# A change to a kernel

A Trainium2 kernel in Tile for eight cores. Each change is traced through the code before it is run; then its result is given, and at the end why.

## The inputs

From the reference program:

~~~python
kernel_name = 'mk_sandwich_d1_jaxref_r8_28b76e'
_drawn_inputs = setup_float32
def setup_float32(seed: int=0):
    np.random.seed(seed)
    _w = jnp.asarray
    def _L0_attn_setup():
        import jax, jax.numpy as jnp
        import numpy as np
        N_HEAD = 32
        ROPE_BASE = 10000.0
        def _rope_cos_sin(T, n_elem, dtype):
            theta = 1.0 / ROPE_BASE ** (jnp.arange(0, n_elem, 2, dtype=dtype) / n_elem)
            seq_idx = jnp.arange(T, dtype=dtype)
            idx_theta = jnp.outer(seq_idx, theta)
            idx_theta2 = jnp.concatenate([idx_theta, idx_theta], axis=-1)
            return (jnp.cos(idx_theta2), jnp.sin(idx_theta2))
        def _apply_rope(x, cos, sin):
            d2 = x.shape[-1] // 2
            rot = jnp.concatenate([-x[..., d2:], x[..., :d2]], axis=-1)
            return x * cos + rot * sin
        key = jax.random.key(0)
        k1, k2, k3, k4 = jax.random.split(key, 4)
        B, T, C = (1, 256, 512)
        s_in = 1.0 / np.sqrt(C)
        return {'x': jax.random.normal(k1, (B, T, C), jnp.float32), 'w_attn': jax.random.normal(k2, (3 * C, C), jnp.float32) * s_in, 'w_proj': jax.random.normal(k3, (C, C), jnp.float32) * s_in, 'adapter_wte': jax.random.normal(k4, (10, C), jnp.float32), 'gating': jnp.ones((1,), jnp.float32)}
    _L0_attn_in = _L0_attn_setup()
    def _L0_ffn_setup():
        import jax, jax.numpy as jnp
        import numpy as np
        D = 512
        F = 1376
        B, S = (4, 256)
        key = jax.random.key(0)
        k_x, k_g, k_u, k_d = jax.random.split(key, 4)
        scale = 0.02
        return {'x': jax.random.normal(k_x, (B, S, D), dtype=jnp.float32), 'W_gate': jax.random.normal(k_g, (F, D), dtype=jnp.float32) * scale, 'W_up': jax.random.normal(k_u, (F, D), dtype=jnp.float32) * scale, 'W_down': jax.random.normal(k_d, (D, F), dtype=jnp.float32) * scale}
    _L0_ffn_in = _L0_ffn_setup()
    _d = {'L0_attn_x': _L0_attn_in['x'], 'L0_attn_w_attn': _L0_attn_in['w_attn'], 'L0_attn_w_proj': _L0_attn_in['w_proj'], 'L0_attn_adapter_wte': _L0_attn_in['adapter_wte'], 'L0_attn_gating': _L0_attn_in['gating'], 'L0_ffn_W_gate': _L0_ffn_in['W_gate'], 'L0_ffn_W_up': _L0_ffn_in['W_up'], 'L0_ffn_W_down': _L0_ffn_in['W_down']}
    _x0 = _d['L0_attn_x']
    _d['L0_attn_x'] = jax.random.normal(jax.random.fold_in(jax.random.key(0), 1), (2, 1024, 512), dtype=_x0.dtype)
    del _x0
    return _d
def setup_float32(seed=0):
    import zlib
    import numpy as np
    out = dict(_drawn_inputs(seed))
    spreads = {}
    factors = {}
    for name, (base, spread) in spreads.items():
        noise = np.random.default_rng([zlib.crc32(name.encode()), seed]).standard_normal(out[name].shape)
        drawn = base * np.exp(spread * noise) if base else spread * noise
        out[name] = jnp.asarray(drawn.astype(out[name].dtype))
    for name, factor in factors.items():
        out[name] = (out[name] * factor).astype(out[name].dtype)
    return out
def setup_inputs():
    return {k: jnp.asarray(v).astype(jnp.bfloat16) for k, v in setup_float32(0).items()}
~~~

## The kernel

This version passes the check below.

~~~python
from contextlib import ExitStack
import numpy as np
import ml_dtypes
import concourse.bass as bass
from concourse import mybir
BF = mybir.dt.bfloat16
F32 = mybir.dt.float32
ACTF = mybir.ActivationFunctionType
ALU = mybir.AluOpType
AX = mybir.AxisListType
T = 1024
C = 512
HD = 16
NH = 8
AT = 10
FH = 688
EXCH = [(0, 512), (512, 512)]
GQ = 256
def input_shard_spec():
    return {
        "L0_attn_w_proj": (("core_a", "core_b", "hbm"), None),
        "L0_ffn_W_gate": ("core_a", ("core_b", "hbm")),
        "L0_ffn_W_up": ("core_a", ("core_b", "hbm")),
        "L0_ffn_W_down": (("core_a", "core_b", "hbm"), None),
    }
def _constants():
    bf = ml_dtypes.bfloat16
    theta = 1.0 / 10000.0 ** (np.arange(0, HD, 2, dtype=np.float32) / HD)
    ang = np.outer(np.arange(T, dtype=np.float32), theta)
    ang = np.concatenate([ang, ang], axis=1).T
    cos = np.tile(np.cos(ang), (NH, 1)).astype(bf)
    sin = np.tile(np.sin(ang), (NH, 1)).astype(bf)
    rot = np.zeros((128, 128), np.float32)
    for h in range(NH):
        for d in range(8):
            rot[h * HD + d + 8, h * HD + d] = -1.0
            rot[h * HD + d, h * HD + d + 8] = 1.0
    p = np.arange(128)
    pos = p // HD
    head = 4 * (pos // 2 % 2) + 2 * (pos // 4) + pos % 2
    small = np.zeros((128, 32), np.float32)
    for m in range(4):
        small[:, 24 + m] = pos % 4 == m
    for h in range(NH):
        small[:, 8 + h] = head == h
        small[:80, 16 + h] = p[:80] // AT == h
    small[:, 2] = 1e-5
    small[:, 3] = -0.5
    sq = np.concatenate([np.eye(128), rot], axis=1).astype(bf)
    return np.concatenate([cos, sin], axis=1), sq, small
def kernel(tc, ins, outs):
    nc = tc.nc
    pid = nc.partition_id()
    batch = pid // 4
    hg = pid % 4
    trig_np, sq_np, small_np = _constants()
    trig_d = nc.inline_tensor(trig_np, name="trig")
    sq_d = nc.inline_tensor(sq_np, name="sqc")
    small_d = nc.inline_tensor(small_np, name="smallc")
    x = ins["L0_attn_x"]
    w_attn = ins["L0_attn_w_attn"]
    w_proj = ins["L0_attn_w_proj"]
    wte = ins["L0_attn_adapter_wte"]
    gating = ins["L0_attn_gating"]
    Wg = ins["L0_ffn_W_gate"]
    Wu = ins["L0_ffn_W_up"]
    Wd = ins["L0_ffn_W_down"]
    out = outs[0]
    groups = [list(range(8))]
    V, G, A, PE = nc.vector, nc.gpsimd, nc.scalar, nc.tensor
    ET = mybir.EngineType
    st = ExitStack()
    with st:
        cst = st.enter_context(tc.sbuf_pool(name="cst", bufs=1))
        wk = st.enter_context(tc.sbuf_pool(name="wk", bufs=2))
        pS = st.enter_context(tc.psum_pool(name="pS", bufs=2))
        pY = st.enter_context(tc.psum_pool(name="pY", bufs=1))
        pM = st.enter_context(tc.psum_pool(name="pM", bufs=3))
        st.enter_context(tc.manual_schedule(engines={ET.PE, ET.Activation, ET.DVE, ET.SP, ET.Pool}))
        def ctile(shape, dt, name):
            return cst.tile(shape, dt, name=name)
        xres = [ctile([128, C], BF, f"xres{e}") for e in range(2)]
        def load_x(e, eng):
            eng.dma_start(out=xres[e][:], in_=x[:, bass.ds(pid * 64 + 512 * e, 64), :])
        def load_w(i, eng):
            rows = w_attn[bass.ds(hg * 128 + i * C, 128), :]
            eng.dma_start(out=wat[:, i, :], in_=rows)
        sq = ctile([128, 256], BF, "sq")
        small = ctile([128, 32], F32, "small")
        wat = ctile([128, 3, C], BF, "wat")
        trig = ctile([128, 2, T], BF, "trig")
        trig_src = trig_d[:, :].rearrange("p (a t) -> p a t", a=2)
        wte8 = ctile([80, C], BF, "wte8")
        gt = ctile([80, 1], BF, "gt")
        wpn = ctile([64, C], BF, "wpn")
        wdn = ctile([64, 2 * FH], BF, "wdn")
        wdl = ctile([64, 96], BF, "wdl")
        wgu = ctile([128, 2, 6, 128], BF, "wgu")
        load_x(0, nc.sync)
        nc.scalar.dma_start(out=sq[:], in_=sq_d[:, :])
        load_w(0, nc.scalar)
        load_x(1, nc.sync)
        load_w(1, nc.scalar)
        load_w(2, nc.sync)
        nc.gpsimd.dma_start(out=small[:], in_=small_d[:, :])
        nc.scalar.dma_start(out=trig[:, :, 0:512], in_=trig_src[:, :, 0:512])
        nc.sync.dma_start(out=wpn[:], in_=w_proj[:, :])
        nc.sync.dma_start(out=wdn[:], in_=Wd[:, :])
        nc.sync.dma_start(out=wdl[:].rearrange("p (a f) -> p a f", a=2),
                          in_=Wd[:, :].rearrange("p (a f) -> p a f", a=2)[:, :, 640:688])
        for i, w in enumerate((Wg, Wu)):
            nc.sync.dma_start(out=wgu[:, i, 0:5, :], in_=w[0:640, :].rearrange("(t p) c -> p t c", p=128))
            nc.sync.dma_start(out=wgu[0:48, i, 5, :], in_=w[640:688, :])
        nc.sync.dma_start(out=trig[:, :, 512:T], in_=trig_src[:, :, 512:T])
        nc.gpsimd.dma_start(out=wte8[:], in_=wte[None, :, :].broadcast_to([NH, AT, C]))
        nc.gpsimd.dma_start(out=gt[:], in_=gating[None, :].broadcast_to([80, 1]))
        xTr = [ctile([128, 8, 4, 64], BF, f"xTr{e}") for e in range(2)]
        wpdall = ctile([128, 8, 15, 64], BF, "wpdall")
        wgall = ctile([128, 8, 2, FH], BF, "wgall")
        rcs = [ctile([128, 8, nq // 8], BF, f"rc{e}") for e, (q0, nq) in enumerate(EXCH)]
        oalls = [[ctile([128, 8, C], BF, "oall0")], [ctile([128, 8, 256], BF, f"oall1{k}") for k in range(2)]]
        shared = [t[:] for t in xTr + [wpdall, wgall] + rcs + oalls[0] + oalls[1]]
        cx = st.enter_context(tc.collective(replica_groups=groups, shared_outs=shared, sems=len(shared)))
        sems = dict(zip([ap.tensor.name for ap in shared], cx.sems))
        incs = {}
        def send(dst, dst_ap, src, **pattern):
            k = dst[:].tensor.name
            incs[k] = cx.remote_dma_broadcast_einops(dst_ap, src, remote_sem=sems[k], **pattern)
        def arrive(dst):
            k = dst[:].tensor.name
            cx.wait_inc(sems[k], incs[k], acquire=[dst[:]])
        A2A = dict(rearrange="R p (S t) -> S p R t")
        AG = dict(repeat="R p f -> S p R f")
        ident = sq[:, 0:128]
        rotT = sq[:, 128:256]
        mhalf = small[:, 3:4]
        wm = ctile([128, 256], BF, "wm")
        V.memset(wm[:], 0.0)
        avb = ctile([80, NH, HD + 1], BF, "avb")
        G.memset(avb[:], 0.0)
        zero = wm[:, 0:128]
        va = ctile([128, 8, NH, 32], BF, "va")
        G.memset(va[:], 1.0)
        wpd = ctile([128, 15, 64], BF, "wpd")
        V.memset(wpd[96:128, 14, :], 0.0)
        junk = ctile([128, 8], BF, "junk")
        A.activation(junk[:], wm[:, 0:8], ACTF.Exp)
        ps = pM.tile([128, 256], F32, name="ps_warm", tag="m")
        for i in range(20):
            PE.matmul(ps[:], wm[:, 0:128], wm[:], start=True, stop=True)
        ycur = {0: pY.tile([128, 2, 256], F32, name="y")}
        started = set()
        def warm(k):
            if ycur:
                ((g, y),) = ycur.items()
            else:
                g, y = None, pY.tile([128, 2, 256], F32, name="y")
            for i in range(k):
                PE.matmul(y[:, 0, :], zero, wm[:], start=g not in started, stop=True, skip_group_check=True)
        def rstd_of(rs, var, n, p=128):
            V.tensor_scalar(rs, var, 1e-5, None, ALU.add)
            G.tensor_tensor(rs, rs, mhalf[0:p, :].broadcast_to([p, n]), ALU.pow)
        waT = ctile([128, 3, 4, 128], BF, "waT")
        def attn_weight(i):
            ps = pM.tile([128, 4, 128], BF, name="ps_wa", tag="m")
            for cc in range(4):
                o = ps[:, cc, :]
                if i < 2:
                    o = o.rearrange("p (r h e) -> p h r e", r=2, h=2)
                PE.transpose(o, wat[:, i, cc * 128:(cc + 1) * 128], ident)
            A.copy(waT[:, i, :, :], ps[:])
        xTs = [ctile([128, 2, 4, 4, 64], BF, f"xTs{e}") for e in range(2)]
        qk = ctile([128, 2, T], BF, "qk")
        kT = ctile([128, 4, T], BF, "kT")
        def stat_rows(src, n):
            s6 = wk.tile([128, 6], F32, name="s6", bufs=4)
            mv = wk.tile([128, 2], F32, name="mvt", bufs=4)
            rs = wk.tile([128, 1], F32, name="rst", bufs=4)
            V.bn_stats(s6[0:n, :], src)
            V.bn_aggr(mv[0:n, :], s6[0:n, :])
            rstd_of(rs[0:n, :], mv[0:n, 1:2], 1, n)
            return mv, rs
        def tokens(e, mv, rs):
            xn = wk.tile([128, C], BF, name="xn")
            V.tensor_scalar(xn[:], xres[e][:], mv[:, 0:1], rs[:], ALU.subtract, ALU.mult)
            for b in range(2):
                ps = pM.tile([128, 4, 64], BF, name="ps_xt", tag="m")
                for cc in range(4):
                    PE.transpose(ps[:, cc, :], xn[64 * b:64 * b + 64, cc * 128:(cc + 1) * 128],
                                 ident[64 * b:64 * b + 64, 64 * b:64 * b + 64])
                (A.copy if b else V.tensor_copy)(
                    xTs[e][:, b, :, :, :], ps[:, None, :, :].broadcast_to([128, 4, 4, 64]))
            send(xTr[e], xTr[e][:].rearrange("p r a t -> p r (a t)"), xTs[e][:].rearrange("p b s a t -> p (b s a t)"),
                 **A2A)
        def quarter(qt, act=False):
            copy = A.copy if act else V.tensor_copy
            xr, r0 = xTr[qt // 2], 4 * (qt % 2)
            sl = slice(qt * 256, qt * 256 + 256)
            ps = pM.tile([128, 2, 256], F32, name="ps_qk", tag="m")
            for i in range(2):
                for cc in range(4):
                    PE.matmul(ps[:, i, :], waT[:, i, cc, :], xr[:, r0:r0 + 4, cc, :], start=cc == 0, stop=cc == 3)
                if i == 0 and not act:
                    yield
            yield
            raw = wk.tile([128, 2, 256], BF, name="raw")
            copy(raw[:], ps[:])
            t1 = wk.tile([128, 2, 256], BF, name="t1")
            t2 = wk.tile([128, 2, 256], BF, name="t2")
            V.tensor_tensor(t1[:], raw[:], trig[:, 0:1, sl].broadcast_to([128, 2, 256]), ALU.mult)
            yield
            ps = pM.tile([128, 2, 256], F32, name="ps_rot", tag="m")
            PE.matmul(ps[:].rearrange("p i t -> p (i t)"), rotT, raw[:].rearrange("p i t -> p (i t)"), start=True,
                      stop=True)
            yield
            V.tensor_tensor(t2[:], ps[:], trig[:, 1:2, sl].broadcast_to([128, 2, 256]), ALU.mult)
            V.tensor_tensor(qk[:, :, sl], t1[:], t2[:], ALU.add)
            for m in range(4):
                V.tensor_scalar(kT[:, m, sl], qk[:, 1, sl], small[:, 24 + m:25 + m], None, ALU.mult)
            yield
            ps = pM.tile([128, 2, NH, HD], F32, name="ps_v", tag="m")
            for t in range(2):
                for cc in range(4):
                    for b in range(2):
                        PE.matmul(ps[64 * b:64 * b + 64, t, :, :], xr[:, r0 + 2 * t + b, cc, :], waT[:, 2, cc, :],
                                  start=cc == 0, stop=cc == 3)
            yield
            copy(va[:, qt * 2:qt * 2 + 2, :, 0:HD], ps[:])
            yield
        akb = ctile([128, NH, AT], BF, "akb")
        def adapter():
            wteT = ctile([128, 4, 80], BF, "wteT")
            ps = pM.tile([128, 4, 80], BF, name="ps_wte", tag="m")
            for cc in range(4):
                PE.transpose(ps[:, cc, :], wte8[:, cc * 128:(cc + 1) * 128], ident[0:80, 0:80])
            A.copy(wteT[:], ps[:])
            yield
            hmg = ctile([80, NH], F32, "hmg")
            V.tensor_scalar(hmg[:], small[0:80, 16:24], gt[:], None, ALU.mult)
            V.tensor_copy(avb[:, :, HD], small[0:80, 16:24])
            ps = pM.tile([128, 512], F32, name="ps_ak", tag="m")
            for cc in range(4):
                PE.matmul(ps[:, 0:AT], waT[:, 1, cc, :], wteT[:, cc, 0:AT], start=cc == 0, stop=cc == 3)
            V.tensor_tensor(akb[:], ps[:, None, 0:AT].broadcast_to([128, NH, AT]),
                            small[:, 8:16].unsqueeze(2).broadcast_to([128, NH, AT]), ALU.mult)
            ps = pM.tile([128, 512], F32, name="ps_av", tag="m")
            for cc in range(4):
                PE.matmul(ps[0:80, 0:128], wteT[:, cc, :], waT[:, 2, cc, :], start=cc == 0, stop=cc == 3)
            V.tensor_tensor(avb[:, :, 0:HD], ps[0:80, 0:128].rearrange("p (h d) -> p h d", h=NH),
                            hmg[:].unsqueeze(2).broadcast_to([80, NH, HD]), ALU.mult)
            yield
        wgT = ctile([128, 2, FH], BF, "wgT")
        wgl = ctile([128, 4, 2, 2, 48], BF, "wgl")
        def chunk_in(c):
            if c < 10:
                f0 = (c // 5) * FH + (c % 5) * 128
                return wdn[:, f0:f0 + 128]
            return wdl[:]
        def wpd_part():
            ps = pM.tile([128, 16, 64], BF, name="ps_wpd", tag="m")
            for cc in range(4):
                PE.transpose(ps[:, cc, :], wpn[:, cc * 128:(cc + 1) * 128], ident[0:64, 0:64])
            for c in range(11):
                np_ = 128 if c < 10 else 96
                PE.transpose(ps[0:np_, 4 + c, :], chunk_in(c), ident[0:64, 0:64])
            V.tensor_copy(wpd[:, 0:14, :], ps[:, 0:14, :])
            V.tensor_copy(wpd[0:96, 14, :], ps[0:96, 14, :])
            send(wpdall, wpdall[:].rearrange("p r a b -> p r (a b)"), wpd[:].rearrange("p a b -> p (a b)"), **AG)
        def wgu_part():
            for i in range(2):
                ps = pM.tile([128, FH], BF, name="ps_wg", tag="m")
                for c in range(6):
                    k = 128 if c < 5 else 48
                    PE.transpose(ps[:, c * 128:c * 128 + k], wgu[0:k, i, c, :], ident[0:k, 0:k])
                yield
                V.tensor_copy(wgT[:, i, :], ps[:])
            send(wgall, wgall[:].rearrange("p r a b -> p r (a b)"), wgT[:].rearrange("p a b -> p (a b)"), **AG)
            yield
        def ffn_arrive():
            arrive(wpdall)
            arrive(wgall)
            G.tensor_copy(wgl[:].rearrange("p g u b f -> p (g u) b f"),
                          wgall[:, :, :, 640:688].rearrange("p (b g) u f -> p (g u) b f", b=2))
        yTs = [ctile([128, nq], BF, f"yT{e}") for e, (q0, nq) in enumerate(EXCH)]
        def width(g, j):
            return GQ if j <= 2 * g else 128
        def scores(g, j, hf):
            n = width(g, j)
            qs = g * GQ + GQ - n
            s = pS.tile([128, 2, 2, 256], F32, name="s")
            for eo in range(2):
                for r in range(2):
                    rr = 64 * r
                    PE.matmul(s[:, r, eo, 0:n], kT[rr:rr + 64, 2 * hf + eo, j * 128:(j + 1) * 128],
                              qk[rr:rr + 64, 0, qs:qs + n], start=eo == 0, stop=True, skip_group_check=True)
            return s
        def expo(g, j, hf, s):
            n = width(g, j)
            pt = wk.tile([128, 4, 256], BF, name="pt", bufs=6)
            A.activation(pt[:, :, 0:n], s[:, :, :, 0:n].rearrange("p a b n -> p (a b) n"), ACTF.Exp, scale=0.25)
            if j >= 2 * g:
                d = pt[:, :, 0:128]
                G.affine_select(d, d, pattern=[[0, 4], [1, 128]], compare_op=ALU.is_ge, fill=0.0, base=0,
                                channel_multiplier=-1)
            return pt
        def adapter_part(g):
            sa = pM.tile([128, 512], F32, name="sa", tag="m")
            PE.matmul(sa[0:80, 0:GQ], akb[:], qk[:, 0, g * GQ:g * GQ + GQ], start=True, stop=True)
            pa = wk.tile([80, GQ], BF, name="pa")
            A.activation(pa[:], sa[0:80, 0:GQ], ACTF.Exp, scale=float(1.0 / np.sqrt(C)))
            yield
            ya = pM.tile([128, 2, NH, HD + 1], F32, name="ya", tag="m")
            for u in range(2):
                PE.matmul(ya[:, u, :, :].rearrange("p h d -> p (h d)"), pa[:, u * 128:u * 128 + 128],
                          avb[:].rearrange("p h d -> p (h d)"), start=u == 0, stop=True, skip_group_check=True)
            yield
            rda = wk.tile([128, 2, NH], F32, name="rda")
            V.reciprocal(rda[:], ya[:, :, :, HD])
            V.tensor_tensor(yad[g][:].rearrange("p u h d -> p (u h) d"),
                            ya[:, :, :, 0:HD].rearrange("p u h d -> p (u h) d"),
                            rda[:].rearrange("p u h -> p (u h)").unsqueeze(2).broadcast_to([128, 2 * NH, HD]),
                            ALU.mult)
            yield
        def av(g, j, hf, pt):
            n = width(g, j)
            if g not in ycur:
                ycur[g] = pY.tile([128, 2, GQ], F32, name="y")
            y = ycur[g]
            started.add(g)
            for r in range(4):
                PE.matmul(y[32 * r:32 * r + 32, hf, GQ - n:GQ], va[:, j, 4 * hf + r, :], pt[:, r, 0:n],
                          start=j == 0 and hf == 0, stop=True, skip_group_check=True)
        yraw, yad = {}, {}
        def finish_y(g):
            q0 = g * GQ
            if g < 3:
                yield 1
            raw = yraw.pop(g)
            yp = pM.tile([128, 2, NH, 32], BF, name="yp", tag="m")
            for u in range(2):
                for hf in range(2):
                    PE.transpose(yp[:, u, 4 * hf:4 * hf + 4, :].rearrange("p r d -> p (r d)"),
                                 raw[:, hf, u * 128:u * 128 + 128], ident)
            rd = wk.tile([128, 2, NH], F32, name="rd")
            yy = wk.tile([128, 2, NH, HD], BF, name="yy")
            V.reciprocal(rd[:], yp[:, :, :, HD])
            V.tensor_tensor(yy[:].rearrange("p u h d -> p (u h) d"),
                            yp[:, :, :, 0:HD].rearrange("p u h d -> p (u h) d"),
                            rd[:].rearrange("p u h -> p (u h)").unsqueeze(2).broadcast_to([128, 2 * NH, HD]),
                            ALU.mult)
            V.tensor_tensor(yy[:], yy[:], yad.pop(g)[:], ALU.add)
            if g == 3:
                warm(10)
            yield 1
            ps = pM.tile([128, 2, 128], BF, name="ps_yt", tag="m")
            for u in range(2):
                PE.transpose(ps[:, u, :], yy[:, u, :, :].rearrange("p h d -> p (h d)"), ident)
            for e, (e0, nq) in enumerate(EXCH):
                if e0 <= q0 < e0 + nq:
                    V.tensor_copy(yTs[e][:, q0 - e0:q0 - e0 + GQ], ps[:].rearrange("p u n -> p (u n)"))
                    if q0 + GQ == e0 + nq:
                        send(rcs[e], rcs[e][:], yTs[e][:], **A2A)
                        if g == 3:
                            warm(8)
                        tails.append(layer_tail(e))
            yield
        prog = {}
        def layer_tail(e):
            q0, nq = EXCH[e]
            t = nq // 8
            n = 2 * t
            fin = e == 1
            if not fin:
                yield 2
                ffn_arrive()
            arrive(rcs[e])
            rc = rcs[e]
            ps = pM.tile([128, 512], F32, name="ps_pr", tag="m")
            for cc in range(4):
                for b in range(2):
                    PE.matmul(ps[b * t:(b + 1) * t, :], rc[:, 4 * b + cc, :], wpdall[:, :, cc, :],
                              start=cc == 0, stop=cc == 3)
            mv, rs = stat_rows(ps[0:n, :], n)
            yield 1
            x1 = wk.tile([128, C], F32, name="x1")
            V.scalar_tensor_tensor(x1[:], ps[:], rs[:], xres[e][:], ALU.mult, ALU.add)
            shift = wk.tile([128, 1], F32, name="shift")
            V.tensor_tensor(shift[:], mv[:, 0:1], rs[:], ALU.mult)
            mv, rs = stat_rows(x1[0:n, :], n)
            yield 1
            if fin:
                warm(20)
            x1s = wk.tile([128, C], F32, name="x1s")
            G.tensor_tensor(x1s[:], x1[:], shift[:].broadcast_to([128, C]), ALU.subtract)
            xm = wk.tile([128, C], BF, name="xm")
            V.tensor_scalar(xm[0:n, :], x1[0:n, :], mv[0:n, 0:1], rs[0:n, :], ALU.subtract, ALU.mult)
            yield 1
            if not fin:
                yield 1
            ps = pM.tile([128, 4, 128], BF, name="ps_xt2", tag="m")
            for cc in range(4):
                PE.transpose(ps[:, cc, 0:n], xm[0:n, cc * 128:(cc + 1) * 128], ident[0:n, 0:n])
            x2T = wk.tile([128, 4, 128], BF, name="x2T")
            V.tensor_copy(x2T[:, :, 0:n], ps[:, :, 0:n])
            if fin:
                warm(5)
            yield 1
            hT = wk.tile([128, 11, 128], BF, name="hT")
            def gate_up(c0, ps, gus=(0, 1)):
                ncn = min(2, 11 - c0)
                np_ = 128 if c0 < 10 else 96
                for gu in gus:
                    for ci in range(ncn):
                        c = c0 + ci
                        for cc in range(4):
                            if c < 10:
                                f0 = (c % 5) * 128
                                lhs = wgall[:, cc + 4 * (c // 5), gu, f0:f0 + 128]
                            else:
                                lhs = wgl[:, cc, gu, :, :].rearrange("p b f -> p (b f)")
                            PE.matmul(ps[0:np_, gu, ci, 0:n], lhs, x2T[:, cc, 0:n], start=cc == 0, stop=cc == 3)
            def silu(c0, ps):
                ncn = min(2, 11 - c0)
                np_ = 128 if c0 < 10 else 96
                sg = wk.tile([128, 2, 128], F32, name="sg")
                A.activation(sg[0:np_, 0:ncn, 0:n], ps[0:np_, 0, 0:ncn, 0:n], ACTF.Silu)
                V.tensor_tensor(hT[0:np_, c0:c0 + ncn, 0:n], sg[0:np_, 0:ncn, 0:n], ps[0:np_, 1, 0:ncn, 0:n], ALU.mult)
            def silu_act(c0, ps):
                ncn = min(2, 11 - c0)
                np_ = 128 if c0 < 10 else 96
                th = wk.tile([128, 2, 128], BF, name="th")
                A.activation(th[0:np_, 0:ncn, 0:n], ps[0:np_, 0, 0:ncn, 0:n], ACTF.Tanh, scale=0.5)
                return th
            def silu_dve(c0, ps, th):
                ncn = min(2, 11 - c0)
                np_ = 128 if c0 < 10 else 96
                sg = wk.tile([128, 2, 128], F32, name="sg")
                V.scalar_tensor_tensor(sg[0:np_, 0:ncn, 0:n], th[0:np_, 0:ncn, 0:n], 1.0, ps[0:np_, 0, 0:ncn, 0:n],
                                       ALU.add, ALU.mult)
                V.scalar_tensor_tensor(hT[0:np_, c0:c0 + ncn, 0:n], sg[0:np_, 0:ncn, 0:n], 0.5,
                                       ps[0:np_, 1, 0:ncn, 0:n], ALU.mult, ALU.mult)
            def down(c0, ps):
                for c in range(c0, min(11, c0 + 2)):
                    np_ = 128 if c < 10 else 96
                    PE.matmul(ps[0:n, :], hT[0:np_, c, 0:n], wpdall[0:np_, :, 4 + c, :], start=c == 0, stop=c == 10)
            def gu_tile():
                return pM.tile([128, 2, 2, 128], F32, name="ps_gu", tag="m")
            if fin:
                pd = pY.tile([128, 512], F32, name="y")
                for c0 in range(0, 14, 2):
                    if c0 < 11:
                        pg = gu_tile()
                        gate_up(c0, pg)
                        silu(c0, pg)
                    if c0 >= 4:
                        down(c0 - 4, pd)
                    yield
                down(10, pd)
                ps = pd
            else:
                old = None
                for c0 in range(0, 11, 2):
                    pg = gu_tile()
                    gate_up(c0, pg, (0,))
                    if old:
                        silu_dve(*old)
                    yield
                    gate_up(c0, pg, (1,))
                    old = (c0, pg, silu_act(c0, pg))
                    yield
                silu_dve(*old)
                yield
                ps = pM.tile([128, 512], F32, name="ps_dn", tag="m")
                for c0 in range(0, 11, 2):
                    down(c0, ps)
                    prog[e] = "down" if c0 < 10 else "done"
                    yield
            mv, rs = stat_rows(ps[0:n, :], n)
            yield
            fn = wk.tile([128, C], F32, name="fn")
            ot = ctile([n, C], BF, f"ot{e}")
            cuts = [(0, 256), (256, 512)] if fin else [(0, 512)]
            for k, (c0, c1) in enumerate(cuts):
                V.tensor_scalar(fn[:, c0:c1], ps[:, c0:c1], mv[:, 0:1], rs[:], ALU.subtract, ALU.mult)
                V.tensor_tensor(ot[:, c0:c1], fn[:, c0:c1], x1s[:, c0:c1], ALU.add)
                send(oalls[e][k], oalls[e][k][:], ot[:, c0:c1], **AG)
            yield 3
            for k, (c0, c1) in enumerate(cuts):
                arrive(oalls[e][k])
                for b in range(2):
                    nc.sync.dma_start(out=out[b, q0:q0 + nq, c0:c1].rearrange("(s i) c -> i s c", s=8),
                                      in_=oalls[e][k][b * t:(b + 1) * t, :, :])
            yield
        mv0, rs0 = stat_rows(xres[0][:], 128)
        attn_weight(0)
        mv1, rs1 = stat_rows(xres[1][:], 128)
        warm(6)
        tokens(0, mv0, rs0)
        attn_weight(1)
        warm(4)
        tokens(1, mv1, rs1)
        attn_weight(2)
        wpd_part()
        ada = adapter()
        next(ada)
        warm(4)
        arrive(xTr[0])
        qa, qb = quarter(0, True), quarter(1, True)
        for q in (qa, qb, qa, qa, qa, qb, qb, qa):
            next(q)
        chunks = [(g, j, hf) for g in range(4) for j in range(2 * g + 2) for hf in range(2)]
        first = {g: chunks.index((g, 0, 0)) for g in range(4)}
        last = {g: max(i for i, c in enumerate(chunks) if c[0] == g) for g in range(4)}
        ready = {0, 1}
        def rest():
            arrive(xTr[1])
            yield from wgu_part()
            for qt in range(2, 4):
                yield from quarter(qt)
                ready.add(qt)
        adq, fins, tails, base = [], [], [], [rest()]
        now = [0]
        held = {}
        def step(q):
            while q:
                if held.get(id(q[0]), 0) > now[0]:
                    return False
                try:
                    held[id(q[0])] = now[0] + (next(q[0]) or 0)
                    return True
                except StopIteration:
                    held.pop(id(q.pop(0)), None)
            return False
        def begin(g):
            yraw[g] = wk.tile([128, 2, GQ], BF, name="yraw")
            yad[g] = wk.tile([128, 2, NH, HD], BF, name="yad")
            adq.append(adapter_part(g))
        def ahead(i):
            if i >= len(chunks):
                return
            g = chunks[i][0]
            if i == first[g] and g:
                while g not in ready:
                    step(base)
                begin(g)
            ss[i] = scores(*chunks[i])
        def late(k):
            if k < 0:
                return
            g, j, hf = chunks[k]
            av(g, j, hf, pts.pop(k))
            if k == last[g]:
                V.tensor_copy(yraw[g][:], ycur.pop(g)[:])
                fins.append(finish_y(g))
        def first_tasks():
            next(ada)
            begin(0)
            yield
            next(qa)
            next(qb)
            next(qb)
            yield
            next(qb)
            yield
        ss, pts = {}, {}
        base.insert(0, first_tasks())
        ahead(0)
        pts[0] = expo(*chunks[0], ss.pop(0))
        for i in range(0, len(chunks) + 2, 2):
            ahead(i + 1)
            for k in (i, i + 1):
                if k and k < len(chunks):
                    pts[k] = expo(*chunks[k], ss.pop(k))
            late(i - 2)
            late(i - 1)
            if i == 0:
                step(base)
            step(adq)
            done = step(fins)
            done = step(tails) or step(base) or done
            done = step(base) or step(tails) or done
            if ycur and (i < 8 or not done):
                warm(5 if i == 0 else 3 if i < 8 else 1)
            ahead(i + 2)
            now[0] += 1
        def drain(q, k=99):
            while k and step(q):
                now[0] += 4
                k -= 1
        now[0] += 4
        drain(fins)
        last_tail = [tails.pop()]
        while prog.get(0) is None:
            drain(tails, 1)
        drain(last_tail, 1)
        while prog[0] != "done":
            drain(tails, 1)
        drain(last_tail, 1)
        drain(tails, 1)
        drain(last_tail, 2)
        drain(tails, 1)
        drain(last_tail, 3)
        while tails or last_tail:
            drain(tails, 1)
            drain(last_tail, 1)
~~~

## The check

Each version is built for the chip and then run in the instruction-level simulator with its race detector on. The run must end, and the outputs must be finite and agree with the reference within bounds. A version can fail by a data race, a semaphore race, a deadlock, NaN or inf, wrong values, a read of memory that it has not written, or a refusal by the build. The simulator fills memory that was never written with NaN and refuses most reads of bytes that still belong to an earlier tile. Tile gives a tile its slot at its first write; tiles of one tag take their slots in the order in which the code first writes them, while other ready work may be reordered; a deadlock over slots is found when the kernel is built.

## Change 1, to the kernel above

~~~diff
--- before.py
+++ after.py
@@ -16,6 +16,7 @@
 FH = 688
 EXCH = [(0, 512), (512, 512)]
 GQ = 256
+SAFE = 300.0
 def input_shard_spec():
     return {
         "L0_attn_w_proj": (("core_a", "core_b", "hbm"), None),
@@ -171,6 +172,7 @@
             A.copy(waT[:, i, :, :], ps[:])
         xTs = [ctile([128, 2, 4, 4, 64], BF, f"xTs{e}") for e in range(2)]
         qk = ctile([128, 2, T], BF, "qk")
+        mqk = ctile([128, 2, 5], F32, "mqk")
         kT = ctile([128, 4, T], BF, "kT")
         def stat_rows(src, n):
             s6 = wk.tile([128, 6], F32, name="s6", bufs=4)
@@ -217,6 +219,7 @@
             V.tensor_tensor(qk[:, :, sl], t1[:], t2[:], ALU.add)
             for m in range(4):
                 V.tensor_scalar(kT[:, m, sl], qk[:, 1, sl], small[:, 24 + m:25 + m], None, ALU.mult)
+            V.tensor_reduce(mqk[:, :, qt + 1], qk[:, :, sl], AX.X, ALU.max, apply_absolute_value=True)
             yield
             ps = pM.tile([128, 2, NH, HD], F32, name="ps_v", tag="m")
             for t in range(2):
@@ -243,6 +246,8 @@
                 PE.matmul(ps[:, 0:AT], waT[:, 1, cc, :], wteT[:, cc, 0:AT], start=cc == 0, stop=cc == 3)
             V.tensor_tensor(akb[:], ps[:, None, 0:AT].broadcast_to([128, NH, AT]),
                             small[:, 8:16].unsqueeze(2).broadcast_to([128, NH, AT]), ALU.mult)
+            V.tensor_reduce(mqk[:, 1, 0:1], ps[:, 0:AT], AX.X, ALU.max, apply_absolute_value=True)
+            G.tensor_scalar(mqk[:, 1, 0:1], mqk[:, 1, 0:1], float(4.0 / np.sqrt(C)), None, ALU.mult)
             ps = pM.tile([128, 512], F32, name="ps_av", tag="m")
             for cc in range(4):
                 PE.matmul(ps[0:80, 0:128], wteT[:, cc, :], waT[:, 2, cc, :], start=cc == 0, stop=cc == 3)
@@ -331,6 +336,82 @@
                 PE.matmul(y[32 * r:32 * r + 32, hf, GQ - n:GQ], va[:, j, 4 * hf + r, :], pt[:, r, 0:n],
                           start=j == 0 and hf == 0, stop=True, skip_group_check=True)
         yraw, yad = {}, {}
+        safe = {}
+        def guard(e):
+            b2 = wk.tile([128, 3], F32, name="b2")
+            V.tensor_reduce(b2[:, 0:1], mqk[:, 0, 2 * e + 1:2 * e + 3], AX.X, ALU.max)
+            V.tensor_reduce(b2[:, 1:2], mqk[:, 1, 0:2 * e + 3], AX.X, ALU.max)
+            V.tensor_scalar(b2[:, 2:3], b2[:, 0:1], b2[:, 1:2], 1e30, ALU.mult, ALU.min)
+            yield
+            ps = pM.tile([128, 512], F32, name="ps_gd", tag="m")
+            PE.matmul(ps[0:1, 0:NH], b2[:, 2:3], small[:, 8:16], start=True, stop=True)
+            yield
+            top = wk.tile([1, 1], F32, name="top")
+            ok = ctile([1, 1], mybir.dt.int32, f"ok{e}")
+            V.tensor_reduce(top[:], ps[0:1, 0:NH], AX.X, ALU.max)
+            V.tensor_scalar(ok[:], top[:], SAFE, None, ALU.is_le)
+            yield
+            safe[e] = nc.values_load(ok[:], engines=[ET.PE, ET.Activation, ET.DVE, ET.Pool], min_val=0, max_val=1)
+            yield
+        def exact(e):
+            for u in range(EXCH[e][1] // 128):
+                qt = EXCH[e][0] // 128 + u
+                q = slice(qt * 128, qt * 128 + 128)
+                K = qt * 128 + 128
+                yx = wk.tile([128, NH, HD + 1], F32, name="yx")
+                for h in range(NH):
+                    r, m = h // 2 % 2, 2 * (h // 4) + h % 2
+                    rows = slice(64 * r, 64 * r + 64)
+                    sp = pS.tile([128, T], F32, name="sp", tag="s")
+                    sx = wk.tile([128, T], F32, name="sx")
+                    for k0 in range(0, K, 512):
+                        k1 = min(K, k0 + 512)
+                        PE.matmul(sp[:, k0:k1], qk[rows, 0, q], kT[rows, m, k0:k1], start=True, stop=True)
+                    V.tensor_copy(sx[:, 0:K], sp[:, 0:K])
+                    d = sx[:, K - 128:K]
+                    G.affine_select(d, d, pattern=[[-1, 128]], compare_op=ALU.is_ge, fill=-3e38, base=0,
+                                    channel_multiplier=1)
+                    mx = wk.tile([128, 1], F32, name="mx")
+                    V.tensor_reduce(mx[:], sx[:, 0:K], AX.X, ALU.max)
+                    V.tensor_scalar(mx[:], mx[:], -0.25, None, ALU.mult)
+                    px = wk.tile([128, T], BF, name="px")
+                    A.activation(px[:, 0:K], sx[:, 0:K], ACTF.Exp, bias=mx[:], scale=0.25)
+                    pp = pS.tile([128, 8, 128], BF, name="pp", tag="s")
+                    for j in range(qt + 1):
+                        PE.transpose(pp[:, j, :], px[:, j * 128:j * 128 + 128], ident)
+                    pt = wk.tile([128, 8, 128], BF, name="ptx")
+                    V.tensor_copy(pt[:, 0:qt + 1, :], pp[:, 0:qt + 1, :])
+                    yo = pS.tile([128, 32], F32, name="yo", tag="s")
+                    for j in range(qt + 1):
+                        PE.matmul(yo[:], pt[:, j, :], va[:, j, h, :], start=j == 0, stop=j == qt)
+                    V.tensor_copy(yx[:, h, :], yo[:, 0:HD + 1])
+                rx = wk.tile([128, NH], F32, name="rx")
+                V.reciprocal(rx[:], yx[:, :, HD])
+                V.tensor_tensor(yx[:, :, 0:HD], yx[:, :, 0:HD], rx[:].unsqueeze(2).broadcast_to([128, NH, HD]), ALU.mult)
+                sa = pS.tile([128, NH, AT], F32, name="sax", tag="s")
+                PE.matmul(sa[:].rearrange("p h a -> p (h a)"), qk[:, 0, q], akb[:].rearrange("p h a -> p (h a)"),
+                          start=True, stop=True)
+                ma = wk.tile([128, NH], F32, name="ma")
+                V.tensor_reduce(ma[:], sa[:], AX.X, ALU.max)
+                da = wk.tile([128, NH, AT], F32, name="da")
+                V.tensor_tensor(da[:], sa[:], ma[:].unsqueeze(2).broadcast_to([128, NH, AT]), ALU.subtract)
+                pa = wk.tile([128, NH * AT], BF, name="pax")
+                A.activation(pa[:], da[:].rearrange("p h a -> p (h a)"), ACTF.Exp, scale=float(1.0 / np.sqrt(C)))
+                pq = pS.tile([128, 128], BF, name="pq", tag="s")
+                PE.transpose(pq[0:80, :], pa[:], ident)
+                pat = wk.tile([80, 128], BF, name="pat")
+                V.tensor_copy(pat[:], pq[0:80, :])
+                ya = pS.tile([128, NH, HD + 1], F32, name="yax", tag="s")
+                PE.matmul(ya[:].rearrange("p h d -> p (h d)"), pat[:], avb[:].rearrange("p h d -> p (h d)"),
+                          start=True, stop=True)
+                V.reciprocal(rx[:], ya[:, :, HD])
+                za = wk.tile([128, NH, HD], F32, name="za")
+                V.tensor_tensor(za[:], ya[:, :, 0:HD], rx[:].unsqueeze(2).broadcast_to([128, NH, HD]), ALU.mult)
+                yb = wk.tile([128, NH, HD], BF, name="yb")
+                V.tensor_tensor(yb[:], yx[:, :, 0:HD], za[:], ALU.add)
+                pz = pS.tile([128, 128], BF, name="pz", tag="s")
+                PE.transpose(pz[:], yb[:].rearrange("p h d -> p (h d)"), ident)
+                V.tensor_copy(yTs[e][:, u * 128:u * 128 + 128], pz[:])
         def finish_y(g):
             q0 = g * GQ
             if g < 3:
@@ -359,6 +440,8 @@
                 if e0 <= q0 < e0 + nq:
                     V.tensor_copy(yTs[e][:, q0 - e0:q0 - e0 + GQ], ps[:].rearrange("p u n -> p (u n)"))
                     if q0 + GQ == e0 + nq:
+                        with tc.If(safe[e] < 1):
+                            exact(e)
                         send(rcs[e], rcs[e][:], yTs[e][:], **A2A)
                         if g == 3:
                             warm(8)
@@ -518,6 +601,7 @@
             for qt in range(2, 4):
                 yield from quarter(qt)
                 ready.add(qt)
+            yield from guard(1)
         adq, fins, tails, base = [], [], [], [rest()]
         now = [0]
         held = {}
@@ -564,6 +648,7 @@
             yield
         ss, pts = {}, {}
         base.insert(0, first_tasks())
+        fins.append(guard(0))
         ahead(0)
         pts[0] = expo(*chunks[0], ss.pop(0))
         for i in range(0, len(chunks) + 2, 2):
~~~

### Trace

1. Hunks in order.
 - `SAFE = 300.0` is a host constant.
 - `mqk = ctile([128, 2, 5], F32, "mqk")` is a new one-buffer SBUF tile of 40 bytes per partition.
 - `quarter` adds a DVE reduce into `mqk[:, :, qt + 1]`, after the `kT` writes.
 - `adapter` adds a DVE reduce from PSUM `ps` (tag "m") into `mqk[:, 1, 0:1]`, and a Pool multiply in place.
 - `guard(e)` reads `mqk`, takes one "m" slot, and writes `b2`, `top`, `ok{e}` and the register value `safe[e]`.
 - `exact(e)` uses tag "s" of `pS` and new wk tiles, and rewrites `yTs[e]`.
 - `finish_y` gains `with tc.If(safe[e] < 1): exact(e)` before the send.
 - `rest` ends with `yield from guard(1)`, and `fins.append(guard(0))` is queued before the main loop.

2. `mqk` has no memset. Its writers are `quarter(qt)`, which writes column `qt + 1` of both planes, and `adapter`, which writes plane 1, column 0. `mqk[:, :, qt + 1]` is [128, 2], and `qk[:, :, sl]` is [128, 2, 256] reduced along X, so the shapes agree. For qt = 0..3 the columns are 1..4, inside 5. Plane 0, column 0 is never written; `guard` reads plane 0 only from `2 * e + 1`, so that hole is harmless.

3. The adapter reduce has one PSUM input, `ps[:, 0:AT]`, and a [128, 1] F32 SBUF output, which DVE may do. The following `G.tensor_scalar` touches SBUF only, which matters because the Trainium skill, on its PSUM page, gives GpSimd no path to PSUM. The Pool multiply reads a DVE result, a dependency that Tile tracks. Both are legal.

4. `guard(0)` reads `mqk[:, 0, 1:3]` and `mqk[:, 1, 0:3]`. The writers needed are `quarter(0)` stage 4, `quarter(1)` stage 4 and the second part of `adapter`. Have all three been emitted by the time the generator first runs? The `quarter` segments with act=True are, by yields: (1) `ps_qk` matmuls, the inner yield being skipped; (2) `raw`, `t1`; (3) `ps_rot`; (4) `t2`, `qk`, `kT` and the new reduce; (5) `ps_v`; (6) `va` copy.

5. The prologue is `for q in (qa, qb, qa, qa, qa, qb, qb, qa): next(q)`. `qa` advances at positions 1, 3, 4, 5 and 8, five segments, so column 1 is written. `qb` advances at positions 2, 6 and 7, three segments, so it stops after `ps_rot`. Column 2 is still unwritten, and so is `qk[:, :, 256:512]`.

6. The remaining `qb` segments sit in `first_tasks`. Its first segment is `next(ada)` and `begin(0)`, its second is `next(qa)`, `next(qb)`, `next(qb)`, and its third is `next(qb)`. The first `next(qb)` of the second segment is the one that emits the reduce into column 2.

7. Loop trip i = 0, in emission order:
 - `ahead(1)` emits the scores of (0, 0, 1), which need only quarter 0.
 - k = 0 is skipped and `expo` runs for k = 1.
 - `late(-2)` and `late(-1)` return at once.
 - `if i == 0: step(base)` runs the first segment of `first_tasks`, because `base.insert(0, first_tasks())` put it ahead of `rest`. The adapter writes `mqk[:, 1, 0:1]`, and `begin(0)` appends to `adq`.
 - `step(adq)` runs the first part of `adapter_part(0)`.
 - `done = step(fins)`: `fins` holds `guard(0)`, `held.get(...)` is 0 and `now[0]` is 0, so it is not held back. The first segment emits `V.tensor_reduce(b2[:, 0:1], mqk[:, 0, 1:3], ...)` and `V.tensor_reduce(b2[:, 1:2], mqk[:, 1, 0:3], ...)`.
 - Only then does `step(tails) or step(base)` run: `tails` is empty, so the second segment of `first_tasks` emits the column 2 reduce.

8. Could scheduling repair that order? The code enters `tc.manual_schedule` with DVE among the engines, and Tile derives dependencies from program order. The read comes before the write, so the later write is ordered after the read, not the reverse. The reader and the writer are also both DVE instructions, on one in-order queue. The reduces therefore read four bytes per partition, in each plane, that nothing has written. The simulator holds NaN there. This follows from the emission order alone and does not depend on data or timing.

9. What would follow if the read were let through? If `b2` column 2 came out NaN, the matmul against `small[:, 8:16]` would spread it, and `is_le` against 300 would probably give 0, so that `exact(0)` runs on every core. NaN would then lie in `b2` and `ps_gd` on the way, though perhaps not in the outputs. The root is still the unwritten read, met first.

10. Remaining places. `guard(1)` follows `quarter(3)` inside `rest`, so columns 3 and 4 are written before it reads `mqk[:, 0, 3:5]` and `mqk[:, 1, 0:5]`; that one is well placed. `safe[0]` is set before `finish_y(1)` needs it, since `fins` is a FIFO with `guard(0)` at its head.

11. PSUM in `exact`: `sp` is 1024 F32, 4 KiB, the same as `s`, and each matmul piece of at most 512 columns stays in one bank. `pS` takes 2 × 2 banks, `pY` one and `pM` three, eight in all, as before. When `finish_y(1)` reaches the If, `expo` has consumed both score tiles of the trip and `ahead(i + 2)` comes later, so no "s" tile with a pending reader blocks the slots. The growth in wk is mainly `sx` 8 KiB, `px` 4 KiB and `ptx` 4 KiB. The large cst tiles (`wgall` about 21.5 KiB, `wpdall` 15 KiB, the `oall` tiles 16 KiB) leave ample room.

12. The If itself: `values_load` names PE, Activation, DVE and Pool, the four engines that `exact` uses. How the builder treats a conditional block inside the manual schedule is not shown in the printed lines, so nothing rests on it.

13. Weighing: the early read by `guard(0)` of `mqk` column 2 is certain on every schedule and precedes any use of the If. The forecast is a failure by a read of never-written memory; the NaN it carries is the nearest alternative label, and a refusal at the If a distant one.

Verdict before the run: it reads memory that it has not written, or goes out of bounds (chance of passing: 5 in 100).

### Result

The version read memory that it had not written, or went out of bounds.

~~~text
concourse.bass_interp.WorkerFailure: Worker process crashed during simulation: 1 (exit code 1), 2 (exit code 1), 3 (exit code 1), 4 (exit code 1), 5 (exit code 1), 6 (exit code 1), 7 (exit code 1), 8 (exit code 1)
Worker 1 raised RuntimeError: Attempt to read data for sbuf tensor mqk_196 (id: 36) accessed memory that's partially uninitialized
(The other workers' errors are in this exception's `raised`, and on stderr.)
~~~

## Trying a fix

Steps 4 to 8 found this fault: the message's sbuf tensor `mqk_196` is `mqk`, and "partially uninitialized" fits column 2, read by `guard(0)` before `qb` writes it. All eight workers crashed; worker 1's error is printed. The guard must be queued after `qb` emits that reduce.

~~~diff
--- before.py
+++ after.py
@@ -644,4 +644,5 @@
             next(qb)
             next(qb)
+            fins.append(guard(0))
             yield
             next(qb)
@@ -649,5 +650,4 @@
         ss, pts = {}, {}
         base.insert(0, first_tasks())
-        fins.append(guard(0))
         ahead(0)
         pts[0] = expo(*chunks[0], ss.pop(0))
~~~

`guard(0)` now starts in trip 1, after columns 0 to 2 are written, and stays ahead of `finish_y(0)` and `finish_y(1)` in `fins`, so `safe[0]` exists at the If. `ps_gd` is open from trip 2 to 3 beside `ps_qk` and `sa`, three "m" tiles for three buffers. `finish_y(0)` reads `yad[0]` in trip 6, before `yad[2]` is written. The first run never showed how `values_load` and the If behave; that is the main risk. Chance of passing: 77 in 100.

The patched version passed the check.

The pass confirms that the moved append cures the fault: the guard's first reduces now come one trip after the column 2 write. It keeps the whole change; what it gives up is one trip, since `finish_y(0)` starts in trip 5 instead of 4. `guard(1)` needs no mending. The run does not show that `exact` was ever taken or gives right values, and the patched version was not run on a chip.

## Why change 1 failed

The deciding rule is the checker's: bytes must be written before they are read, and Tile's dependencies follow the order of emission, so a write emitted later cannot serve an earlier read. Before the change `mqk` and its reader did not exist, and what the first trip reads across queues is already emitted: `adapter_part(0)` reads `akb` and `qk[:, 0, 0:256]` after their writes. On a chip the guard would decide from leftover SBUF bytes instead of the bound for tokens 256 to 511, so it could skip `exact(0)` when it is needed. That follows from the code; not run.

The trace in hindsight. The forecast was right, by the true cause. Steps 5 to 8 decided it, and they hold.

Step 9's "would probably give 0" is a guess about how max, min and `is_le` treat NaN, and the run stopped earlier. Step 12 leaves open the unprinted builder behaviour for `tc.If` under the manual schedule. The failing run got through the build, and the patched version, which keeps the If, passed, so that doubt and the PSUM and space counts of step 11 are settled for the check. Whether `exact` gives right values was shown by neither run. No second fault appeared.

To carry over. When a change adds a reader to work split over hand-stepped generators, count each generator's advances up to the reader's first step and confirm that every column it reads has been emitted, above all when the reader sits in a different queue from its writers.
